# Start-up of the TensorE stream: filler matmuls around the first query projections and scores, and split waits before the first attention-weighted sum

A Trainium2 kernel in raw Bass, reviewed for correctness before it was run.

## The reference

~~~python
import numpy as np
import jax
import jax.numpy as jnp
def _softmax(x, axis=-1):
    return jax.nn.softmax(x, axis=axis)
def _gelu(x):
    return jax.nn.gelu(x, approximate=True)
def _silu(x):
    return jax.nn.silu(x)
def _sigmoid(x):
    return jax.nn.sigmoid(x)
def _layernorm(x, axis=-1, eps=1e-05):
    m = jnp.mean(x, axis=axis, keepdims=True)
    v = jnp.var(x, axis=axis, keepdims=True)
    return (x - m) / jnp.sqrt(v + eps)
def _scatter_add(tgt, idx, src, axis=0):
    return tgt.at[idx].add(src)
def _segment_sum(src, seg, n):
    return jax.ops.segment_sum(src, seg, n)
kernel_name = 'mk_lm_tower_d1_tok_ids256_r4_a6a9c9'
def setup_inputs(seed: int=0):
    np.random.seed(seed)
    _w = jnp.asarray
    def _rec_inputs():
        import jax
        import jax.numpy as jnp
        _rk = jax.random.key(seed)
        x = jax.random.randint(jax.random.fold_in(_rk, 1), (4, 512), 0, 12564, jnp.int32)
        return x
    x = _rec_inputs()
    def _L0_tok_setup():
        import jax, jax.numpy as jnp
        import numpy as np
        VOCAB = 50257
        C = 5
        D = 64
        B = 8
        S = 1024
        key = jax.random.key(seed)
        k1, k2 = jax.random.split(key)
        x = jax.random.randint(k1, (B, S), 0, VOCAB, dtype=jnp.int32)
        emb_table = jax.random.normal(k2, (VOCAB, C, D), dtype=jnp.float32) * 0.02
        return {'x': x, 'emb_table': emb_table}
    _L0_tok_all = _L0_tok_setup()
    _L0_tok_in = {k: v for k, v in _L0_tok_all.items() if k in ('emb_table',)}
    del _L0_tok_all
    def _L0_attn_setup():
        import jax, jax.numpy as jnp
        import numpy as np
        import math
        B, T, D_MODEL = (1, 512, 64)
        N_Q, N_KV = (16, 1)
        D_HEAD = D_MODEL // N_KV
        QPG = N_Q // N_KV
        ROPE_BASE = 10000.0
        WINDOW = 128
        EPS = 1.1920929e-07
        NEG = -1e+30
        def _rope(x, base=ROPE_BASE):
            t, d = (x.shape[-2], x.shape[-1])
            freqs = base ** (-2.0 * jnp.arange(d // 2, dtype=jnp.float32) / d)
            theta = jnp.arange(t, dtype=jnp.float32)[:, None] * freqs[None, :]
            cos, sin = (jnp.cos(theta), jnp.sin(theta))
            x1, x2 = (x[..., 0::2], x[..., 1::2])
            r1 = x1 * cos - x2 * sin
            r2 = x1 * sin + x2 * cos
            return jnp.stack([r1, r2], axis=-1).reshape(x.shape)
        def _rmsnorm(x, w):
            return x * jax.lax.rsqrt(jnp.mean(x * x, axis=-1, keepdims=True) + EPS) * w
        key = jax.random.key(seed)
        k0, k1, k2, k3 = jax.random.split(key, 4)
        x = jax.random.normal(k0, (B, T, D_MODEL), dtype=jnp.float32)
        wq = jax.random.normal(k1, (QPG * N_KV * D_HEAD, D_MODEL), dtype=jnp.float32) * 0.02
        wkv = jax.random.normal(k2, (2 * D_HEAD * N_KV, D_MODEL), dtype=jnp.float32) * 0.02
        wo = jax.random.normal(k3, (D_MODEL, D_HEAD * N_Q * N_KV), dtype=jnp.float32) * 0.02
        q_norm_w = jnp.ones((D_HEAD,), dtype=jnp.float32)
        k_norm_w = jnp.ones((D_HEAD,), dtype=jnp.float32)
        return {'x': x, 'wq': wq, 'wkv': wkv, 'wo': wo, 'q_norm_w': q_norm_w, 'k_norm_w': k_norm_w}
    _L0_attn_all = _L0_attn_setup()
    _L0_attn_in = {k: v for k, v in _L0_attn_all.items() if k in ('wq', 'wkv', 'wo', 'q_norm_w', 'k_norm_w')}
    del _L0_attn_all
    def _L0_ffn_setup():
        import jax, jax.numpy as jnp
        import numpy as np
        B, A = (1024, 8)
        IN, OUT = (64, 64)
        SH1, SH2 = (64, 128)
        EH1, EH2 = (128, 64)
        E, TOPK = (4, 2)
        def _shared_mlp(x, W1, b1, W2, b2, W3, b3):
            h = jax.nn.relu(x @ W1 + b1)
            h = jax.nn.relu(h @ W2 + b2)
            return h @ W3 + b3
        def _experts_mlp(x, eW1, eb1, eW2, eb2, eW3, eb3):
            h = jax.nn.relu(jnp.einsum('baf,efh->ebah', x, eW1) + eb1[:, None, None, :])
            h = jax.nn.relu(jnp.einsum('ebah,ehg->ebag', h, eW2) + eb2[:, None, None, :])
            o = jnp.einsum('ebag,ego->ebao', h, eW3) + eb3[:, None, None, :]
            return jnp.moveaxis(o, 0, -1)
        key = jax.random.key(seed)
        ks = jax.random.split(key, 16)
        s = 0.05
        return {'x': jax.random.normal(ks[0], (B, A, IN), jnp.float32), 'sW1': jax.random.normal(ks[1], (IN, SH1), jnp.float32) * s, 'sb1': jnp.zeros((SH1,), jnp.float32), 'sW2': jax.random.normal(ks[2], (SH1, SH2), jnp.float32) * s, 'sb2': jnp.zeros((SH2,), jnp.float32), 'sW3': jax.random.normal(ks[3], (SH2, OUT), jnp.float32) * s, 'sb3': jnp.zeros((OUT,), jnp.float32), 'eW1': jax.random.normal(ks[4], (E, IN, EH1), jnp.float32) * s, 'eb1': jnp.zeros((E, EH1), jnp.float32), 'eW2': jax.random.normal(ks[5], (E, EH1, EH2), jnp.float32) * s, 'eb2': jnp.zeros((E, EH2), jnp.float32), 'eW3': jax.random.normal(ks[6], (E, EH2, OUT), jnp.float32) * s, 'eb3': jnp.zeros((E, OUT), jnp.float32), 'gW': jax.random.normal(ks[7], (IN, E), jnp.float32) * s, 'gb': jnp.zeros((E,), jnp.float32)}
    _L0_ffn_all = _L0_ffn_setup()
    _L0_ffn_in = {k: v for k, v in _L0_ffn_all.items() if k in ('sW1', 'sb1', 'sW2', 'sb2', 'sW3', 'sb3', 'eW1', 'eb1', 'eW2', 'eb2', 'eW3', 'eb3', 'gW', 'gb')}
    del _L0_ffn_all
    return {'x': x, 'L0_tok_emb_table': _L0_tok_in['emb_table'], 'L0_attn_wq': _L0_attn_in['wq'], 'L0_attn_wkv': _L0_attn_in['wkv'], 'L0_attn_wo': _L0_attn_in['wo'], 'L0_attn_q_norm_w': _L0_attn_in['q_norm_w'], 'L0_attn_k_norm_w': _L0_attn_in['k_norm_w'], 'L0_ffn_sW1': _L0_ffn_in['sW1'], 'L0_ffn_sb1': _L0_ffn_in['sb1'], 'L0_ffn_sW2': _L0_ffn_in['sW2'], 'L0_ffn_sb2': _L0_ffn_in['sb2'], 'L0_ffn_sW3': _L0_ffn_in['sW3'], 'L0_ffn_sb3': _L0_ffn_in['sb3'], 'L0_ffn_eW1': _L0_ffn_in['eW1'], 'L0_ffn_eb1': _L0_ffn_in['eb1'], 'L0_ffn_eW2': _L0_ffn_in['eW2'], 'L0_ffn_eb2': _L0_ffn_in['eb2'], 'L0_ffn_eW3': _L0_ffn_in['eW3'], 'L0_ffn_eb3': _L0_ffn_in['eb3'], 'L0_ffn_gW': _L0_ffn_in['gW'], 'L0_ffn_gb': _L0_ffn_in['gb']}
def reference(x, L0_tok_emb_table, L0_attn_wq, L0_attn_wkv, L0_attn_wo, L0_attn_q_norm_w, L0_attn_k_norm_w, L0_ffn_sW1, L0_ffn_sb1, L0_ffn_sW2, L0_ffn_sb2, L0_ffn_sW3, L0_ffn_sb3, L0_ffn_eW1, L0_ffn_eb1, L0_ffn_eW2, L0_ffn_eb2, L0_ffn_eW3, L0_ffn_eb3, L0_ffn_gW, L0_ffn_gb):
    import jax
    import jax.numpy as jnp
    def _L0_tok_ref(x, emb_table):
        import jax, jax.numpy as jnp
        import numpy as np
        VOCAB = 50257
        C = 5
        D = 64
        B = 8
        S = 1024
        Bn, Sn = x.shape
        _, Cn, Dn = emb_table.shape
        x_pad = jnp.concatenate([x, jnp.zeros((Bn, Cn), dtype=x.dtype)], axis=1)
        out = emb_table[x_pad[:, 0:Sn], 0]
        for i in range(1, Cn):
            out = out + emb_table[x_pad[:, i:Sn + i], i]
        return out
    def _L0_attn_ref(x, wq, wkv, wo, q_norm_w, k_norm_w):
        import jax, jax.numpy as jnp
        import numpy as np
        import math
        B, T, D_MODEL = (1, 512, 64)
        N_Q, N_KV = (16, 1)
        D_HEAD = D_MODEL // N_KV
        QPG = N_Q // N_KV
        ROPE_BASE = 10000.0
        WINDOW = 128
        EPS = 1.1920929e-07
        NEG = -1e+30
        def _rope(x, base=ROPE_BASE):
            t, d = (x.shape[-2], x.shape[-1])
            freqs = base ** (-2.0 * jnp.arange(d // 2, dtype=jnp.float32) / d)
            theta = jnp.arange(t, dtype=jnp.float32)[:, None] * freqs[None, :]
            cos, sin = (jnp.cos(theta), jnp.sin(theta))
            x1, x2 = (x[..., 0::2], x[..., 1::2])
            r1 = x1 * cos - x2 * sin
            r2 = x1 * sin + x2 * cos
            return jnp.stack([r1, r2], axis=-1).reshape(x.shape)
        def _rmsnorm(x, w):
            return x * jax.lax.rsqrt(jnp.mean(x * x, axis=-1, keepdims=True) + EPS) * w
        Bx, Tx, C = x.shape
        q = x @ wq.T
        kv = x @ wkv.T
        k, v = (kv[..., :N_KV * D_HEAD], kv[..., N_KV * D_HEAD:])
        q = q.reshape(Bx, Tx, QPG, N_KV, D_HEAD).transpose(0, 2, 3, 1, 4)
        k = k.reshape(Bx, Tx, 1, N_KV, D_HEAD).transpose(0, 2, 3, 1, 4)
        v = v.reshape(Bx, Tx, 1, N_KV, D_HEAD).transpose(0, 2, 3, 1, 4)
        q = _rmsnorm(_rope(q), q_norm_w)
        k = _rmsnorm(_rope(k), k_norm_w)
        rows = jnp.arange(Tx)[:, None]
        cols = jnp.arange(Tx)[None, :]
        mask = (cols <= rows) & (rows - cols <= WINDOW)
        scale = 1.0 / math.sqrt(D_HEAD)
        scores = jnp.einsum('bqgtd,bqgsd->bqgts', q, k) * scale
        scores = jnp.where(mask[None, None, None], scores, NEG)
        attn = jax.nn.softmax(scores, axis=-1)
        out = jnp.einsum('bqgts,bqgsd->bqgtd', attn, v)
        out = out.transpose(0, 3, 1, 2, 4).reshape(Bx, Tx, QPG * N_KV * D_HEAD)
        return out @ wo.T
    def _L0_ffn_ref(x, sW1, sb1, sW2, sb2, sW3, sb3, eW1, eb1, eW2, eb2, eW3, eb3, gW, gb):
        import jax, jax.numpy as jnp
        import numpy as np
        B, A = (1024, 8)
        IN, OUT = (64, 64)
        SH1, SH2 = (64, 128)
        EH1, EH2 = (128, 64)
        E, TOPK = (4, 2)
        def _shared_mlp(x, W1, b1, W2, b2, W3, b3):
            h = jax.nn.relu(x @ W1 + b1)
            h = jax.nn.relu(h @ W2 + b2)
            return h @ W3 + b3
        def _experts_mlp(x, eW1, eb1, eW2, eb2, eW3, eb3):
            h = jax.nn.relu(jnp.einsum('baf,efh->ebah', x, eW1) + eb1[:, None, None, :])
            h = jax.nn.relu(jnp.einsum('ebah,ehg->ebag', h, eW2) + eb2[:, None, None, :])
            o = jnp.einsum('ebag,ego->ebao', h, eW3) + eb3[:, None, None, :]
            return jnp.moveaxis(o, 0, -1)
        all_out = _experts_mlp(x, eW1, eb1, eW2, eb2, eW3, eb3)
        shared = _shared_mlp(x, sW1, sb1, sW2, sb2, sW3, sb3)
        gates = jax.nn.softmax(x @ gW + gb, axis=-1)
        topv, topi = jax.lax.top_k(gates, TOPK)
        topw = jax.nn.softmax(topv, axis=-1)
        sel = jnp.take_along_axis(all_out, topi[:, :, None, :], axis=-1)
        gated = jnp.sum(sel * topw[:, :, None, :], axis=-1)
        return shared + gated
    h = _L0_tok_ref(x, L0_tok_emb_table)
    h = h + _L0_attn_ref(_layernorm(h, axis=-1), L0_attn_wq, L0_attn_wkv, L0_attn_wo, L0_attn_q_norm_w, L0_attn_k_norm_w)
    h = h + _L0_ffn_ref(_layernorm(h, axis=-1), L0_ffn_sW1, L0_ffn_sb1, L0_ffn_sW2, L0_ffn_sb2, L0_ffn_sW3, L0_ffn_sb3, L0_ffn_eW1, L0_ffn_eb1, L0_ffn_eW2, L0_ffn_eb2, L0_ffn_eW3, L0_ffn_eb3, L0_ffn_gW, L0_ffn_gb)
    return h
_drawn_inputs = setup_inputs
def setup_inputs(seed=0):
    import zlib
    import numpy as np
    out = dict(_drawn_inputs(seed))
    spreads = {'L0_attn_q_norm_w': (1.0, 0.2),
     'L0_attn_k_norm_w': (1.0, 0.2),
     'L0_ffn_sb1': (0.0, 0.1),
     'L0_ffn_sb2': (0.0, 0.1),
     'L0_ffn_sb3': (0.0, 0.1),
     'L0_ffn_eb1': (0.0, 0.1),
     'L0_ffn_eb2': (0.0, 0.1),
     'L0_ffn_eb3': (0.0, 0.1),
     'L0_ffn_gb': (0.0, 0.1)}
    factors = {}
    for name, (base, spread) in spreads.items():
        noise = np.random.default_rng([zlib.crc32(name.encode()), seed]).standard_normal(out[name].shape)
        drawn = base * np.exp(spread * noise) if base else spread * noise
        out[name] = jnp.asarray(drawn.astype(out[name].dtype))
    for name, factor in factors.items():
        out[name] = (out[name] * factor).astype(out[name].dtype)
    return out
~~~

## The kernel before

This version passed the check below.

Parts that the change does not touch are left out, as marked.

~~~python
import concourse.bass as bass
import concourse.mybir as mybir
import numpy as np
from contextlib import ExitStack
FP32 = mybir.dt.float32
I32 = mybir.dt.int32
ALU = mybir.AluOpType
ACT = mybir.ActivationFunctionType
AX = mybir.AxisListType
B, S, D = 4, 512, 64
C = 5
H = 16
PAIRS = H // 2
P = 128
TILES = S // P
SLOTS = S // P
WIN = 2 * P
E, EH1, EH2, SH1, SH2 = 4, 128, 64, 64, 128
LN_EPS, RMS_EPS = 1e-5, 1.1920929e-07
def _columns(parts):
    at, where = 0, {}
    for name, width in parts:
# ... lines 23 to 25 left out
EARLY, EARLY_W = _columns([("ident", P), ("cos", TILES * D), ("sin", TILES * D), ("qn", D), ("kn", D), ("ident2", D)])
LATE, LATE_W = _columns([("wo", PAIRS * D), ("eW2", E * EH2), ("sW3", D), ("eW3", 2 * P), ("eb1", E),
                         ("eb2", 2), ("sb2", 1), ("sb1", 1), ("eb3", E * D), ("sb3", D), ("before", E * E)])
W64, W64_W = _columns([("wq", H * D), ("wkv", 2 * D), ("sW1", SH1), ("eW1", E * EH1), ("sW2", SH2), ("gW", E)])
NORM = {what: i for i, what in enumerate([("x", 0), ("x", 1), ("x", 2), ("f", 0), ("x", 3), ("f", 1), ("f", 2),
                                          ("f", 3)])}
def build(nc, tok, table, early_d, late_d, w64_d, gb_d, out):
    with ExitStack() as ctx:
        def sb(name, shape, dt=FP32):
            return ctx.enter_context(nc.sbuf_tensor(name, shape, dt))
        def sem(name):
            return ctx.enter_context(nc.semaphore(name))
        idx = sb("idx", [P, B * SLOTS], I32)
        emb = sb("emb", [P, B, 2 * SLOTS, C * D])
        early = sb("early", [P, EARLY_W])
        late = sb("late", [P, LATE_W])
        w64 = sb("w64", [D + 1, W64_W])
# ... lines 43 to 84 left out
        bank = [ctx.enter_context(nc.psum_tensor(f"bank{i}", [P, 512], FP32)) for i in range(8)]
        QP0, QP1, QT, OP, DN = bank[0], bank[1], bank[2], bank[6], bank[7]
        SC = bank[3:5]
        def ffn_bank(f, stage):
            if f == B - 1:
                return bank[{"T": 0, "G": 2, "F0": 3, "F1": 4, "F2": 5, "F3": 6, "F4": 7,
                             "S0": 0, "S1": 2, "S2": 3, "L1": 4, "L2": 5, "L0": 6}[stage]]
            return {"F3": QP1, "S0": QP0, "S2": QP1, "L2": QP1}.get(stage, bank[5])
        def y_banks(b):
            return (QT, QP0) if b == B - 1 else (QP1, QP1)
        def k_bank(b):
            return bank[3] if b == 0 else QP0
        def unit(b, t, half):
            return TILES * half + t if b == 0 else 2 * TILES * b + 2 * t + half
        def q_bank(b, t, half):
            if b == 0:
                return bank[([3, 4, 5, 6] if half == 0 else [0, 1, 7, 5])[t]]
            return (QP0, QP1)[half]
        def ec(name):
            o, w = EARLY[name]
            return early[:, o:o + w]
        def lc(name, rows=P):
            o, w = LATE[name]
# ... lines 108 to 135 left out
        s_qsq = sem("s_qsq")
        s_qs = sem("s_qs")
        s_qr = sem("s_qr")
        s_qt = sem("s_qt")
# ... lines 140 to 174 left out
        HALVES = [[(0, 0, WIN), (1, WIN, WIN)], [(2, 0, WIN), (3, WIN, P)]]
        HALF_W = [2 * WIN, WIN + P]
# ... lines 177 to 193 left out
        def _(pool):
# ... lines 195 to 240 left out
            def key_stack(b):
# ... lines 242 to 245 left out
                def step(ins):
                    steps[0] += 1
                    ins.then_inc(s_krot, 1)
                    pool.wait_ge(s_krot, steps[0])
                cos = ec("cos").rearrange("p (t d) -> p t d", d=D)
                sin = ec("sin").rearrange("p (t d) -> p t d", d=D)
                step(pool.tensor_tensor(kq[:, 0], kq[:, 1], cos, ALU.mult))
                for e in range(2):
                    step(pool.tensor_tensor(kq[:, 2, :, e::2], kq[:, 1, :, 1 - e::2], sin[:, :, e::2], ALU.mult))
# ... lines 255 to 284 left out
        def _(act):
            act.dma_start(early[:, :], early_d).then_inc(s_early, 16)
            def keep_xT(b):
                act.wait_ge(s_xTp, NORM["x", b] + 1)
# ... lines 289 to 352 left out
            def keep_qst(n):
                act.wait_ge(s_qt, n + 1)
                if n >= 2:
                    act.wait_ge(s_sc, 4 * (n - 1))
                act.activation(qst[n % 2][:, :], QT[:, :], ACT.Copy).then_inc(s_qst, 1)
            def keep_kst(b):
                act.wait_ge(s_kp, b + 1)
# ... lines 360 to 463 left out
        def _(dve):
# ... lines 465 to 535 left out
            def query_scale(asked, b, t, halves=(0, 1)):
# ... lines 537 to 539 left out
                for i in halves:
                    dve.scalar_tensor_tensor(qn[:, t, 8 * i:8 * i + 8, :],
                                             q_bank(b, t, i)[:, :].rearrange("p (h d) -> p h d", d=D), -0.5,
                                             spread(qstat[t % 2][:, 4, 8 * i:8 * i + 8], D),
                                             ALU.mult, ALU.mult).then_inc(s_qs, 1)
            def note(ins):
                links[0] += 1
                return ins.then_inc(s_dve, 1)
            def turn(b, first, pairs=2):
                n, heads = PAIRS * b + first, slice(2 * first, 2 * (first + pairs))
                src, shape = qn[:, :, heads, :], [P, TILES, 2 * pairs, D]
                cos, sin = [ec(x).rearrange("p (t d) -> p t d", d=D).unsqueeze(2) for x in ("cos", "sin")]
                by_cos, by_sin = [x[:, 0:TILES * 2 * pairs * D].rearrange("p (t h d) -> p t h d", t=TILES, d=D)
                                  for x in (qcos, qsin)]
                dve.wait_ge(s_qs, unit(b, TILES - 1, 2 * first // 8) + 1)
                if n:
                    dve.wait_ge(s_qr, n)
                for e in range(2):
                    note(dve.tensor_tensor(by_sin[:, :, :, e::2], src[:, :, :, 1 - e::2],
                                           sin[:, :, :, e::2].broadcast_to(shape[:3] + [D // 2]), ALU.mult))
                link(dve.tensor_tensor(by_cos, src, cos.broadcast_to(shape), ALU.mult))
                if b:
                    dve.wait_ge(s_qt, n - PAIRS + pairs)
# ... lines 563 to 622 left out
                        gw[f % 2][:, :, 2 * i:2 * i + 2].unsqueeze(3).broadcast_to([P, SLOTS, 2, D]), ALU.mult)
                    ins.then_inc(s_l3, 1)
                dve.wait_ge(s_l3, 3 * f + 2)
            def finish(f):
                link(dve.reduce_sum(fsum[:, 0], eo2[:, :, :, :].rearrange("p j e d -> p j d e"), AX.X))
                dve.wait_ge(s_f3, 3 * f + 3)
                dve.wait_ge(s_base, 6 * f + 6)
                dve.tensor_tensor(fsum[:, 1], ffn_bank(f, "L0")[:, 0:SLOTS * D].rearrange("p (j d) -> p j d", d=D),
                                  base[:, 4], ALU.add).then_inc(s_l3, 1)
                dve.wait_ge(s_l3, 3 * f + 3)
                dve.tensor_tensor(h[:, f, :, :], fsum[:, 0], fsum[:, 1], ALU.add).then_inc(s_fin, 1)
            def ffn_middle(b, slot):
                f = b - 1 if slot >= 2 else b - 2
                if f >= 0:
                    if slot == 0:
                        weigh_experts(f)
                    elif slot == 3:
                        centre(h[:, f, :, :])
                        asked["f"] = deviation()
                    elif slot == 4:
                        norm_scale(asked["f"], NORM["f", f])
                    elif slot == 5:
                        gate_max(f)
                    elif slot == 6:
                        gate_probabilities(f)
                    elif slot == 7:
                        gate_weights(f)
            def ffn_end(b, slot):
                f = b - 1 if slot >= 2 else b - 2
                if f >= 0:
                    if slot == 1:
                        finish(f)
                    elif slot == 6:
                        gate_ranks(f)
            def divide(n):
                dve.wait_ge(s_r0, n + 1)
                link(dve.tensor_tensor(nw[:, :], DN[:, :], r0[:, :], ALU.mult))
                link(dve.scalar_tensor_tensor(nw[:, :], nw[:, :], 2.0, r0[:, :], ALU.subtract, ALU.mult))
                b = n // PAIRS
                if b:
                    dve.wait_ge(s_yTp, b)
                dve.scalar_tensor_tensor(oT[:, n % PAIRS, :], OP[:, :], -1.0, nw[:, :],
                                         ALU.mult, ALU.mult).then_inc(s_oT, 1)
            def add_y(b):
                dve.wait_ge(s_y, b + 1)
                dve.tensor_tensor(h[:, b, :, :], h[:, b, :, :],
                                  y_banks(b)[1][:, 0:SLOTS * D].rearrange("p (j d) -> p j d", d=D), ALU.add).then_inc(s_h, 1)
            dve.memset(qst[1][:, :], 1.0).then_inc(s_warm, 1)
            for i in range(2):
                for a in range(2):
                    dve.memset(kst[i][D * (1 - a):D * (1 - a) + D, a, :], 0.0).then_inc(s_warm, 1)
            norm_scale(embed(0), 0)
            dve.wait_ge(s_early, 16)
            link(dve.tensor_tensor(gs[:, :], ec("qn"), ec("kn"), ALU.mult))
            link(dve.tensor_scalar(gs[:, :], gs[:, :], float(D) ** 0.5, None, ALU.mult))
            link(dve.tensor_scalar(sq[:, 1, :], gs[:, :], -1.0, None, ALU.mult))
            link(dve.tensor_tensor(sq[:, 0, :], gs[:, :], sq[:, 1, :], ALU.max))
            link(dve.reduce_max(shift[:, 0:1], sq[:, 0, :], AX.X))
            link(dve.tensor_scalar(shift[:, 1:2], shift[:, 0:1], -1.0, 80.0, ALU.mult, ALU.add))
            dve.tensor_scalar(shift[:, 1:2], shift[:, 1:2], 0.0, None, ALU.min).then_inc(s_shift, 1)
            key_root = key_sums(0)
            sums = {0: query_sums(0, 0, (0,))}
            key_norm(key_root, 0)
            for t in range(TILES):
                if t + 1 < TILES:
                    sums[t + 1] = query_sums(0, t + 1, (0,))
                query_scale(sums[t], 0, t, (0,))
            turn(0, 0, 1)
            asked["x"] = embed(1)
            sums = [query_sums(0, t, (1,)) for t in range(2)]
            for b in range(B):
                for p in range(PAIRS):
                    n = b * PAIRS + p
                    if p == 2 and b:
                        add_y(b - 1)
                    if p == 7 and b + 1 < B:
                        turn(b + 1, 0)
                    if p == 7 or b == B - 1 and p >= 3:
                        ffn_middle(b, p)
                    middle(b + 1, p)
                    if n == 0:
                        turn(0, 1, 1)
                    if n < 2:
                        for t in (2 * n, 2 * n + 1):
                            query_scale(sums[t], 0, t, (1,))
                    if p < 3:
                        turn(b, 2 * p + 2)
                    if p == 0:
                        ffn_middle(b, p)
                    if n == 0:
                        sums += [query_sums(0, t, (1,)) for t in range(2, TILES)]
                    if n:
                        divide(n - 1)
                    ffn_end(b, p)
            f = B - 1
            weigh_experts(f - 1)
            divide(B * PAIRS - 1)
            finish(f - 1)
            add_y(f)
            dve.wait_ge(s_h, B)
            centre(h[:, f, :, :])
            norm_scale(deviation(), NORM["f", f])
            gate_max(f)
            gate_probabilities(f)
            gate_ranks(f)
            gate_weights(f)
            weigh_experts(f)
            finish(f)
        @block.tensor
        def _(pe):
            def transpose_x(kind, b):
                n = NORM[kind, b]
                pe.wait_ge(s_xn, n + 1)
                if n == 0:
                    pe.wait_ge(s_early, 16)
                elif kind == "x":
                    if b == 1:
                        pe.wait_ge(s_qs, TILES + 1)
                    pe.wait_ge(s_kst, 2 * b)
                    if b > 2:
                        pe.wait_ge(s_f2r, 3 * (b - 3) + 1)
                elif b:
                    pe.wait_ge(s_l3, 3 * b if b < B - 1 else 3 * b - 2)
                dst = QP0 if kind == "x" else ffn_bank(b, "T")
                for j in range(SLOTS):
                    last = pe.transpose(dst[0:D, j * P:(j + 1) * P], xn[:, j, :], ident)
                last.then_inc(s_xTp, 1)
            def project_kv(b):
                pe.wait_ge(s_xT, b + 1)
                pe.wait_ge(s_w64, 32)
                for t in range(TILES):
                    last = pe.matmul(QP0[:, t * 2 * D:(t + 1) * 2 * D], xT[0:D, t * P:(t + 1) * P], wc("wkv"),
                                     start=True, stop=True)
                last.then_inc(s_kv, 1)
            def project_q(b, t, halves=(0, 1)):
                if b and t == 0:
                    pe.wait_ge(s_kv_read, 2 * b + 2)
                    if b >= 2:
                        pe.wait_ge(s_h, b - 1)
                for i in halves:
                    if b:
                        pe.wait_ge(s_qs, unit(b, t, 0))
                    elif i == 1 and t == 0:
                        pe.wait_ge(s_kv_read, 2)
                    elif i == 1 and t == 3:
                        pe.wait_ge(s_qs, 3)
                    pe.matmul(q_bank(b, t, i)[:, :], xT[0:D, t * P:(t + 1) * P], wc("wq")[:, 512 * i:512 * i + 512],
                              start=True, stop=True).then_inc(s_q, 1)
            def transpose_k(b):
                pe.wait_ge(s_ktok, 2 * b + 2)
                if b:
                    pe.wait_ge(s_qs, 2 * TILES * (b + 1))
                else:
                    pe.wait_ge(s_qs, 1)
                for t in range(TILES):
                    last = pe.transpose(k_bank(b)[:, t * P:(t + 1) * P], ktok[:, t].rearrange("p a d -> p (a d)"), ident)
                last.then_inc(s_kp, 1)
            def end(b, slot):
                if b < B:
                    if slot == 0:
                        transpose_x("x", b)
                    elif 2 <= slot <= 5:
                        project_q(b, slot - 2)
                    elif slot == 6:
                        transpose_k(b)
            def transpose_q(n):
                b, p = n // PAIRS, n % PAIRS
                if p % 2 == 0 or n == 1:
                    pe.wait_ge(s_qr, n + 1 if n < 2 else n + 2)
                if n:
                    pe.wait_ge(s_qst, n)
                for t in range(TILES):
                    src = qs[:, t, 2 * p:2 * p + 2, :].rearrange("p a d -> p (a d)")
                    last = pe.transpose(QT[:, t * P:(t + 1) * P], src, ident)
                last.then_inc(s_qt, 1)
            def scores(n):
                if n % H == 0:
                    pe.wait_ge(s_kst, 2 * (n // H + 1))
                pe.wait_ge(s_qst, n // 2 + 1)
                for half in range(2):
                    u = 2 * n + half
                    if u >= 2:
                        pe.wait_ge(s_p, u - 1)
                    bk = SC[u % 2]
                    for kt, c, w in HALVES[half]:
                        for odd in range(2):
                            o = D * odd
                            seen = slice(o, min(o + P + D, w))
                            last = pe.matmul(bk[o:o + D, c + seen.start:c + seen.stop],
                                             kst[n // H % 2][:, n % 2, kt * P + o:kt * P + o + D],
                                             qst[n // 2 % 2][:, kt * P + seen.start:kt * P + seen.stop],
                                             start=True, stop=True, skip_group_check=True)
                    last.then_inc(s_sc, 1)
            def weigh(n):
                if n % PAIRS == 0:
                    pe.wait_ge(s_kv_read, 2 * (n // PAIRS) + 1)
                pe.wait_ge(s_m, 4 * n + 4)
                if n:
                    pe.wait_ge(s_oT, n)
                else:
                    pe.wait_ge(s_qs, 2 * TILES)
                for t in range(TILES):
                    w = WIN if t < TILES - 1 else P
                    for hh in range(2):
                        pe.matmul(OP[D * hh:D * hh + D, t * P:t * P + w], v[n // PAIRS % 2][:, t, :],
                                  pT[n % 2][:, hh, t * WIN:t * WIN + w],
                                  start=(t == 0), stop=(t == TILES - 1), skip_group_check=True)
                for hh in range(2):
                    pe.matmul(DN[D * hh:D * hh + D, 0:P], ones[:, :], pT[n % 2][:, hh, 0:P], start=True, stop=False,
                              skip_group_check=True)
                pe.wait_ge(s_ps, 2 * n + 2)
                for hh in range(2):
                    last = pe.matmul(DN[D * hh:D * hh + D, P:S], ones[:, :],
                                     pS[n % 2][:, hh].rearrange("p t w -> p (t w)"), start=False, stop=True,
                                     skip_group_check=True)
                last.then_inc(s_pv, 1)
            def output_T(b, quads=range(PAIRS // 2)):
                if b == 0:
                    pe.wait_ge(s_late, 16)
                if b < B - 1:
                    pe.wait_ge(s_oT, (b + 1) * PAIRS)
                    if b:
                        pe.wait_ge(s_l3, 3 * b - 1)
                else:
                    pe.wait_ge(s_qst, B * PAIRS)
                bk = y_banks(b)[0]
                for q in quads:
                    if b == B - 1:
                        pe.wait_ge(s_oT, b * PAIRS + 2 * q + 2)
                    for odd in range(2):
                        p = 2 * q + odd
                        last = pe.matmul(bk[D * odd:D * odd + D, :], lc("wo")[:, p * D:(p + 1) * D], oT[:, p, :],
                                         start=(q == 0), stop=(q == PAIRS // 2 - 1), skip_group_check=True)
                if q == PAIRS // 2 - 1:
                    last.then_inc(s_yTp, 1)
            def output(b):
                pe.wait_ge(s_yT, b + 1)
                if b == B - 1:
                    pe.wait_ge(s_f2r, 3 * b - 2)
                yv = yT[:, :].rearrange("d (p j) -> d j p", j=SLOTS)
                for j in range(SLOTS):
                    last = pe.matmul(y_banks(b)[1][:, j * D:(j + 1) * D], yv[:, j, :], ec("ident2"),
                                     start=True, stop=True)
                last.then_inc(s_y, 1)
            def keep_warm(bk, data, count):
                for _ in range(count):
                    pe.matmul(bk[0:D, :], ones[:, :], data, start=True, stop=True)
            def gates(f):
                pe.wait_ge(s_fxT, f + 1)
                bk = ffn_bank(f, "G")
                for j in range(SLOTS):
                    last = pe.matmul(bk[:, j * E:(j + 1) * E], fxT[:, j * P:(j + 1) * P], wc("gW", D + 1),
                                     start=True, stop=True)
                last.then_inc(s_g, 1)
            def first(f, i):
                bk = ffn_bank(f, f"F{i}")
                if f < B - 1 and i == 0:
                    pe.wait_ge(s_gc, f + 1)
                elif f < B - 1 and i == 3:
                    pe.wait_ge(s_qs, min(f + 3, B) * 2 * TILES)
                    pe.wait_ge(s_h, f + 1)
                elif f < B - 1:
                    pe.wait_ge(s_f1r, (E + 1) * f + min(i, 3))
                elif i == 2:
                    pe.wait_ge(s_l3, 3 * f)
                if i == 0:
                    last = pe.matmul(bk[0:SH1, :], wc("sW1"), fxT[0:D, :], start=True, stop=True)
                else:
                    last = pe.matmul(bk[:, :], wc("eW1")[:, (i - 1) * EH1:i * EH1], fxT[0:D, :], start=True, stop=True)
                last.then_inc(s_f1, 1)
            def second(f, i):
                bk = ffn_bank(f, f"S{i}")
                pe.wait_ge(s_f1r, (E + 1) * f + (1, 3, 5)[i])
                if f < B - 1 and i == 0:
                    pe.wait_ge(s_kst, 2 * min(f + 3, B))
                elif f < B - 1 and i == 1:
                    pe.wait_ge(s_f1r, (E + 1) * (f + 1))
                if f == B - 1 and i == 1:
                    pe.wait_ge(s_gc, B)
                if i == 0:
                    last = pe.matmul(bk[:, :], wc("sW2", SH1), hs1[:, :], start=True, stop=True)
                for k in range(2 if i else 0):
                    e = 2 * (i - 1) + k
                    last = pe.matmul(bk[D * k:D * k + D, :], lc("eW2")[:, e * EH2:(e + 1) * EH2],
                                     he1[:, e, :], start=True, stop=True)
                last.then_inc(s_f2, 1)
            def third(f, i):
                bk = ffn_bank(f, f"L{i}")
                pe.wait_ge(s_f2r, 3 * f + i + 1)
                if i == 0:
                    pe.wait_ge(s_l3, 3 * f + 1)
                for j in range(SLOTS):
                    if i == 0:
                        last = pe.matmul(bk[:, j * D:(j + 1) * D], hs2[:, j * P:(j + 1) * P], lc("sW3"),
                                         start=True, stop=True)
                    else:
                        last = pe.matmul(bk[:, j * P:(j + 1) * P], he2[:, i - 1, j * P:(j + 1) * P],
                                         lc("eW3")[:, (i - 1) * P:i * P], start=True, stop=True)
                last.then_inc(s_f3, 1)
            def ffn_middle(b, slot):
                f = b - 1 if slot >= 2 else b - 2
                if f >= 0:
                    if slot == 0:
                        third(f, 1)
                        third(f, 2)
                    elif slot == 5:
                        gates(f)
                    elif slot == 6:
                        first(f, 1)
                    elif slot == 7:
                        first(f, 4)
                        second(f, 0)
            def ffn_end(b, slot):
                f = b - 1 if slot >= 2 else b - 2
                if f >= 0:
                    if slot == 0:
                        third(f, 0)
                    elif slot == 4:
                        transpose_x("f", f)
                    elif slot == 5:
                        first(f, 0)
                    elif slot == 6:
                        first(f, 2)
                        first(f, 3)
                    elif slot == 7:
                        second(f, 1)
                        second(f, 2)
            pe.wait_ge(s_ones, 2)
            pe.wait_ge(s_warm, 1)
            keep_warm(DN, qst[1][:, :], 16)
            transpose_x("x", 0)
            project_kv(0)
            for t in range(TILES):
                project_q(0, t, (0,))
            for t in range(TILES):
                project_q(0, t, (1,))
            transpose_k(0)
            transpose_q(0)
            pe.wait_ge(s_warm, 5)
            for b in range(B):
                for p in range(PAIRS):
                    n = b * PAIRS + p
                    scores(2 * n)
                    if n + 1 < B * PAIRS and p < PAIRS - 1:
                        transpose_q(n + 1)
                    if p == 1 and b + 1 < B:
                        project_kv(b + 1)
                    if p == 1 and b:
                        output_T(b - 1)
                    ffn_middle(b, p)
                    scores(2 * n + 1)
                    if n:
                        weigh(n - 1)
                    if n + 1 < B * PAIRS and p == PAIRS - 1:
                        transpose_q(n + 1)
                    end(b + 1, p)
                    if p == 1 and b:
                        output(b - 1)
                    ffn_end(b, p)
            f = B - 1
            third(f - 1, 1)
            third(f - 1, 2)
            output_T(f, range(PAIRS // 2 - 1))
            weigh(B * PAIRS - 1)
            third(f - 1, 0)
            spare = SC[0]
            tables = early[:, EARLY["cos"][0]:EARLY["cos"][0] + S]
            keep_warm(spare, tables, 3)
            output_T(f, range(PAIRS // 2 - 1, PAIRS // 2))
            keep_warm(spare, tables, 1)
            output(f)
            keep_warm(spare, tables, 5)
            transpose_x("f", f)
            keep_warm(spare, tables, 1)
            gates(f)
            first(f, 0)
            first(f, 1)
            first(f, 2)
            second(f, 0)
            first(f, 3)
            second(f, 1)
            first(f, 4)
            third(f, 1)
            second(f, 2)
            third(f, 2)
            third(f, 0)
def _tables():
    f32 = np.float32
    freqs = np.power(f32(10000.0), (f32(-2.0) * np.arange(D // 2, dtype=f32) / f32(D)).astype(f32)).astype(f32)
    theta = (np.arange(S, dtype=f32)[:, None] * freqs[None, :]).astype(f32)
    cos, sin = np.repeat(np.cos(theta), 2, 1), np.repeat(np.sin(theta), 2, 1)
    sign = np.tile(np.array([-1.0, 1.0], f32), D // 2)
    by_tile = lambda a: a.reshape(TILES, P, D).transpose(1, 0, 2).reshape(P, TILES * D)
    e = np.arange(E)
    return {
        "ident": np.eye(P, dtype=f32), "cos": by_tile(cos), "sin": by_tile(sin * sign), "ident2": np.tile(np.eye(D, dtype=f32), (2, 1)),
        "before": np.tile((e[None, :] < e[:, None]).astype(f32).reshape(1, E * E), (P, 1)),
    }
def _pack(where, width, rows, parts):
    a = np.zeros((rows, width), np.float32)
    for name, part in parts.items():
        o, w = where[name]
        assert part.shape[1] == w, name
        a[:part.shape[0], o:o + w] = part
    return a
def kernel(**inputs):
    import concourse.bacc as bacc
    from concourse.bass_utils import run_bass_kernel_spmd
    i = {k.replace("L0_", ""): np.asarray(a) for k, a in inputs.items()}
    t = _tables()
    rows = lambda a: np.tile(a.reshape(1, -1), (P, 1))
    early = _pack(EARLY, EARLY_W, P, {**{k: t[k] for k in ("ident", "cos", "sin", "ident2")},
                                      "qn": rows(i["attn_q_norm_w"]), "kn": rows(i["attn_k_norm_w"])})
    eW3 = np.zeros((P, 2, 2, D), np.float32)
    for e in range(E):
        eW3[D * (e % 2):D * (e % 2) + D, e // 2, e % 2] = i["ffn_eW3"][e]
    late = _pack(LATE, LATE_W, P, {
        "wo": i["attn_wo"].T.reshape(PAIRS, P, D).transpose(1, 0, 2).reshape(P, -1),
        "eW2": i["ffn_eW2"].transpose(1, 0, 2).reshape(EH1, -1), "sW3": i["ffn_sW3"], "eW3": eW3.reshape(P, -1),
        "eb1": i["ffn_eb1"].T, "eb2": i["ffn_eb2"].reshape(2, P).T, "sb2": i["ffn_sb2"].reshape(-1, 1),
        "sb1": i["ffn_sb1"].reshape(-1, 1), "eb3": rows(i["ffn_eb3"]), "sb3": rows(i["ffn_sb3"]),
        "before": t["before"]})
    w64 = _pack(W64, W64_W, D, {
        "wq": i["attn_wq"].T, "wkv": i["attn_wkv"].T, "sW1": i["ffn_sW1"],
        "eW1": i["ffn_eW1"].transpose(1, 0, 2).reshape(D, -1), "sW2": i["ffn_sW2"], "gW": i["ffn_gW"]})
    arrays = {
        "tok": np.ascontiguousarray(i["x"].reshape(B, P, SLOTS).transpose(1, 0, 2).reshape(P, B * SLOTS)),
        "table": np.ascontiguousarray(i["tok_emb_table"].reshape(-1, C * D)),
        "early": early, "late": late, "w64": w64,
        "gb": np.ascontiguousarray(i["ffn_gb"].reshape(1, E)),
    }
    nc = bacc.Bacc("TRN2", target_bir_lowering=False, num_devices=1)
    aps = [nc.dram_tensor("in_" + n, a.shape, mybir.dt.from_np(a.dtype), kind="ExternalInput").ap()
           for n, a in arrays.items()]
    out = nc.dram_tensor("out_h", (B, S, D), FP32, kind="ExternalOutput").ap()
    build(nc, *aps, out)
    r = run_bass_kernel_spmd(nc, [{"in_" + n: a for n, a in arrays.items()}], core_ids=[0])
    return r.results[0]["out_h"]
~~~

## The change

The change keeps the TensorE clock warm through the start-up stretch, where it would otherwise idle while VectorE normalises the first batch's queries. It adds `keep_warm` matmuls on cos and sin table data, aimed at PSUM banks with no live result at that moment. It also relaxes the first `weigh`: the `OP` matmuls start once bank 6 is free, and only the `DN` matmuls wait for bank 7. `tables` moves up so that both the start and the tail can use it.

~~~diff
--- before.py
+++ after.py
@@ -819,15 +819,17 @@
                 pe.wait_ge(s_m, 4 * n + 4)
                 if n:
                     pe.wait_ge(s_oT, n)
                 else:
-                    pe.wait_ge(s_qs, 2 * TILES)
+                    pe.wait_ge(s_qs, TILES)
                 for t in range(TILES):
                     w = WIN if t < TILES - 1 else P
                     for hh in range(2):
                         pe.matmul(OP[D * hh:D * hh + D, t * P:t * P + w], v[n // PAIRS % 2][:, t, :],
                                   pT[n % 2][:, hh, t * WIN:t * WIN + w],
                                   start=(t == 0), stop=(t == TILES - 1), skip_group_check=True)
+                if n == 0:
+                    pe.wait_ge(s_qs, 2 * TILES - 1)
                 for hh in range(2):
                     pe.matmul(DN[D * hh:D * hh + D, 0:P], ones[:, :], pT[n % 2][:, hh, 0:P], start=True, stop=False,
                               skip_group_check=True)
                 pe.wait_ge(s_ps, 2 * n + 2)
@@ -953,17 +955,24 @@
             transpose_x("x", 0)
             project_kv(0)
             for t in range(TILES):
                 project_q(0, t, (0,))
+            tables = early[:, EARLY["cos"][0]:EARLY["cos"][0] + S]
             for t in range(TILES):
+                if t == TILES - 1:
+                    keep_warm(QT, tables, 6)
                 project_q(0, t, (1,))
             transpose_k(0)
             transpose_q(0)
+            keep_warm(bank[4], tables, 1)
             pe.wait_ge(s_warm, 5)
             for b in range(B):
                 for p in range(PAIRS):
                     n = b * PAIRS + p
                     scores(2 * n)
+                    if n == 0:
+                        pe.wait_ge(s_qs, TILES)
+                        keep_warm(OP, tables, 2)
                     if n + 1 < B * PAIRS and p < PAIRS - 1:
                         transpose_q(n + 1)
                     if p == 1 and b + 1 < B:
                         project_kv(b + 1)
@@ -985,9 +994,8 @@
             output_T(f, range(PAIRS // 2 - 1))
             weigh(B * PAIRS - 1)
             third(f - 1, 0)
             spare = SC[0]
-            tables = early[:, EARLY["cos"][0]:EARLY["cos"][0] + S]
             keep_warm(spare, tables, 3)
             output_T(f, range(PAIRS // 2 - 1, PAIRS // 2))
             keep_warm(spare, tables, 1)
             output(f)
~~~

## The check

The check is the build for the chip, then a run in the instruction-level simulator with its race detector on. The run must end, and the outputs must be finite and agree with the reference within bounds. The ways it can end:

A. it passes
B. a data race: two accesses to the same memory (SBUF, PSUM or DRAM) that nothing orders, a PSUM bank conflict among them
C. a semaphore race: a wait that different increments can meet, or an increment or clear that is not ordered with a wait and can change what the wait sees
D. deadlock or hang: instructions wait on each other for ever, whether the build finds the cycle, the simulator stops, or the run times out
E. NaN or inf turns up in an output or on the way
F. wrong values: finite, but they differ from the reference by more than the check allows
G. a read of memory that was never written or still holds another tile's data, or an access out of bounds
H. the build refuses the kernel: no space, an operand or instruction that the hardware rules do not allow, or a check of the builder such as low-precision accumulation
I. the chip stops the program with an error

## The review, before the run

**Relaxed waits in `weigh(0)`.** For batch 0, `unit(0, t, half)` is `4*half + t`.
- `OP` is bank 6, last held by `q_bank(0, 3, 0)`, unit 3. `wait_ge(s_qs, TILES)` (4) covers it.
- `DN` is bank 7, held by `q_bank(0, 2, 1)`, unit 6. `2 * TILES - 1` (7) covers it.
- VectorE increments `s_qs` in order: four for half 0, two at n = 0, two at n = 1. The scale of a unit needs that unit's sums, so earlier reads of the bank come first.
- Nothing later relied on the old 8. `project_q(1, 0)` waits for 8 itself, and bank 5 is next written only after that.

**Deadlock.** The new `s_qs >= 4` after `scores(0)` is already met. `transpose_q(0)` waits for `s_qr`, and `turn(0, 0, 1)` waits for `s_qs >= 4` before producing it. For the 7, VectorE reaches t = 2 at n = 1 before `divide(0)`, so there is no cycle.

**`keep_warm(QT, tables, 6)`.** In the code shown, bank 2 has no earlier user. `transpose_q(0)` then overwrites all 512 columns on the same engine. Safe.

**`keep_warm(OP, tables, 2)`.** It is guarded by `s_qs >= 4`. `weigh(0)` later opens with `start=True`, and its tiles cover columns 0 to 511. Safe.

**Operands.** `tables` is 256 cos plus 256 sin columns of `early`. PE has waited for `s_early` in `transpose_x("x", 0)`, and for `s_ones`. 512 fp32 columns fill exactly one bank. Groups are closed with start and stop, and the name is still in scope at the tail.

**`keep_warm(bank[4], tables, 1)`.** Ordering is sound: bank 4 held unit 1, and `project_q(0, 3, (1,))` waited for `s_qs >= 3`. The contents are the concern.

Bank 4 is `SC[1]`, which holds half 1 of every head. `scores` does not overwrite the whole bank. For `odd = 0`, `seen` is `slice(0, min(192, w))`, so rows 0–63, columns 192–255 of key tile 2 are never written. No score matmul ever covers them.

Before the change, that patch held raw projected queries from `q_bank(0, 1, 0)`. These have magnitude around 0.16, so their exponentials are harmless. Now it holds column sums of the cos table for t = 3, positions 384–511:
- `ones` must be 1.0, since `DN` is used as the plain softmax denominator.
- At the lowest frequency (1.33e-4), theta is 0.05–0.07, so the sum is about 128.
- At frequency index 22 the sum is already about 88.6. Indices 23 to 31 lie above that.

The exponential code is left out. `HALF_W = [2 * WIN, WIN + P]` and the single step of `s_p` per score half suggest one 128-partition activation over columns 0–383. The factor 8 is folded into `gs`. `shift[:, 1:2]` is `min(80 - max|gs|, 0)`, which is 0 for these norm weights. So exp receives about 128 unscaled, and fp32 overflows near 88.7. Infinity lands in `pT` for every head and persists, because nothing rewrites the patch until the tail.

The patch is outside the window (query > key + 128), so the mask, signalled by `s_m`, must remove it. A multiplying mask gives inf × 0 = NaN, and `weigh` would carry that through all 128 key rows into `OP` and `DN`. A selecting mask would write zero, but infinity would still have turned up on the way. The change is harmless only if the exponential skips the patch, or if selection is used and intermediates are not checked.

Bank 3 is not exposed in the same way: the only filler written there comes at the tail, after the last exponential.

**Least trust:** `keep_warm(bank[4], tables, 1)`, for the values it leaves behind.

Chances: A 31, B 4, C 1, D 1, E 58, F 3, G 1, H 1, I 0.

Forecast: E

## The result

The version produced NaN or inf.

~~~text
NonfiniteError: dt.float32@bank4_set:[[512, 128], [1, 384]]_acted has 1408 nonfinite elements, 2.864583333333333%
~~~

## The repair

A later version passed the same check. Against the failing version:

~~~diff
--- before.py
+++ after.py
@@ -957,26 +957,25 @@
             for t in range(TILES):
                 project_q(0, t, (0,))
             tables = early[:, EARLY["cos"][0]:EARLY["cos"][0] + S]
             for t in range(TILES):
                 if t == TILES - 1:
                     keep_warm(QT, tables, 6)
                 project_q(0, t, (1,))
             transpose_k(0)
             transpose_q(0)
-            keep_warm(bank[4], tables, 1)
+            keep_warm(OP, tables, 1)
             pe.wait_ge(s_warm, 5)
             for b in range(B):
                 for p in range(PAIRS):
                     n = b * PAIRS + p
                     scores(2 * n)
                     if n == 0:
-                        pe.wait_ge(s_qs, TILES)
                         keep_warm(OP, tables, 2)
                     if n + 1 < B * PAIRS and p < PAIRS - 1:
                         transpose_q(n + 1)
                     if p == 1 and b + 1 < B:
                         project_kv(b + 1)
                     if p == 1 and b:
                         output_T(b - 1)
                     ffn_middle(b, p)
                     scores(2 * n + 1)
~~~

## Which parts matter

Each of these was run through the same check:

- only the part of the repair at lines 966 to 966 (from `keep_warm(bank[4], tables, 1)`) of the failing version: passed the check
- only the part of the repair at lines 973 to 973 (from `pe.wait_ge(s_qs, TILES)`) of the failing version: produced NaN or inf, as before

## Why

**The fault** is `keep_warm(bank[4], tables, 1)`, placed just before the first `scores`. Its ordering is sound. The trouble is the values it leaves in a bank that later work only partly overwrites.

**What stays in the bank.** `SC = bank[3:5]` and `bk = SC[u % 2]`, so bank 4 takes half 1 of every head. `HALVES[1]` is `[(2, 0, WIN), (3, WIN, P)]`. The score matmuls write only `seen = slice(o, min(o + P + D, w))`:
- Key tile 2, `odd = 0` writes rows 0–63, columns 0–191.
- Key tile 2, `odd = 1` writes rows 64–127, columns 64–255.
- Key tile 3 writes only columns 256 and up.

Rows 0–63, columns 192–255 are therefore never written by a score. `start=True` does not help: the Trainium skill's page on PSUM says it clears the written-bits and leaves unwritten bytes with their old, readable data.

**What the filler put there.** `pe.matmul(bk[0:D, :], ones[:, :], data, ...)` writes rows 0–63 and all 512 columns. With `ones` equal to 1, every row receives the column sums of `tables`. Columns 192–255 are the cos table for t = 3, positions 384–511, with each frequency in two adjacent columns.

**The arithmetic.** The frequency is f = 10^(-i/8), and the sum is about 128·cos(447.5f)·sin(64f)/(64f).
- For i = 22 it is about 89.4, and it rises to nearly 128 at i = 31.
- For i = 15 it is about 107, because 447.5f is close to a full turn.
- For i = 21 it is about 62, and the remaining frequencies stay lower.

An fp32 exponential overflows near 88.7. Eleven frequencies exceed that: 15 and 22 to 31. Eleven × 2 columns × 64 rows = 1408 elements.

The tool reports exactly 1408 nonfinite elements in `bank4_set:[[512, 128], [1, 384]]_acted`, which is 128 partitions by 384 columns. 1408 / 49152 is the printed 2.8646 %. The shape shows that the activation reads the whole half, unwritten patch included. The count fits an exponential with no reduction of its input. The shift is `min(80 - max|gs|, 0)`, which is 0 for these norm weights.

Before the change the same patch held raw queries from `q_bank(0, 1, 0)`, of magnitude near 0.16. It was just as stale, but its exponential was finite.

**The repair.** The run of parts decides. Changing only that line to `keep_warm(OP, tables, 1)` passes. Removing only `pe.wait_ge(s_qs, TILES)` fails as before.

The new target is safe. `transpose_q(0)` comes before it and waits for `s_qr`; `turn(0, 0, 1)` waits for `s_qs` to reach 4, after which bank 6 is no longer needed for queries. `weigh(0)` then covers all 512 columns of `OP`, and its `start=True` matmul clears the bits first, so no filler survives.

The removed wait was redundant in the failing version, since `turn(0, 0, 1)` already required the same count. It has nothing to do with the fault.

The repair cures the overflow: the large sums no longer reach the exponential. It does not make the scores cover the patch. Old query values are still read there and must still be discarded by the mask.

**Not settled.** The activation and mask code is left out. The evidence does not show whether the infinities would have reached the output, because the tool names the activation's result and not an output. The message does not name the head either.

## On a chip

The stale sums would be exponentiated on a chip too, since the Trainium skill's PSUM page says unwritten bytes keep their data and stay readable. Whether the output is harmed depends on what the chip's exponential returns for such inputs, which is not shown, and on mask code that is left out: a multiplying mask would turn infinity into NaN and spread it through `weigh`, while a selecting one would discard it. No chip run is shown.

## The review in hindsight

The review named the cause and chose the letter that came about. The deciding step was working out which columns `seen` leaves unwritten ("rows 0–63, columns 192–255 of key tile 2 are never written"), then asking what number the filler had put there. Inferring a single activation over columns 0–383 from `HALF_W` was also borne out by the shape in the message.

One real flaw lies in the sums. "At frequency index 22 the sum is already about 88.6. Indices 23 to 31 lie above that." The sum at index 22 is about 89.4, above the overflow point and not just below it. Index 15 was not examined; its phase wraps to nearly a full turn and gives about 107. Nine frequencies would predict 1152 bad elements, whereas eleven give the 1408 reported. The forecast did not depend on this.

## What to carry to other kernels

When dummy work is aimed at a "free" PSUM bank, check more than ordering: ask whether the bank's next user overwrites every element that a later engine reads. A matmul with `start=True` clears written-bits and not data, so regions skipped by narrowed score windows keep whatever was there last. If an exponential reads such a region before the mask, compute the magnitude of the leftover; the same single filler matmul passed once it was moved to a bank whose next group covers it fully.
